# A change to a kernel

A Trainium2 kernel in Tile. Each change is traced through the code before it is run; then its result is given, and at the end why.

## The inputs

From the reference program:

~~~python
kernel_name = 'mk_conv_preact_d1_conv_nchw256_8b64b0'
def setup_inputs(seed: int = 0):
    np.random.seed(seed)
    _w = jnp.asarray
    def _rec_inputs():
        import jax
        import jax.numpy as jnp
        _gk = jax.random.key(seed)
        x = 7.22e-05 + 1 * jax.random.normal(jax.random.fold_in(_gk, 1), (32, 256, 32, 32), jnp.float32)
        return x
    x = _rec_inputs()
    def _L0_conv_setup():
        import jax, jax.numpy as jnp
        import numpy as np
        N_HEADS = 8
        EMBED_C = 256
        OUT_C = 256
        MASK_CENTER = True
        def _to_multihead(t):
            B, C, S = t.shape
            return jnp.transpose(t.reshape(B, N_HEADS, C // N_HEADS, S), (0, 1, 3, 2))
        key = jax.random.key(seed)
        ks = jax.random.split(key, 5)
        B, C, H, W = (32, 256, 32, 32)
        x = jax.random.normal(ks[0], (B, C, H, W), dtype=jnp.float32)
        s = 1.0 / np.sqrt(C)
        q_w = jax.random.normal(ks[1], (EMBED_C, C), dtype=jnp.float32) * s
        q_b = jax.random.normal(ks[2], (EMBED_C,), dtype=jnp.float32) * s
        kv_w = jax.random.normal(ks[3], (EMBED_C + OUT_C, C), dtype=jnp.float32) * s
        kv_b = jax.random.normal(ks[4], (EMBED_C + OUT_C,), dtype=jnp.float32) * s
        return {'x': x, 'q_w': q_w, 'q_b': q_b, 'kv_w': kv_w, 'kv_b': kv_b}
    _L0_conv_all = _L0_conv_setup()
    _L0_conv_in = {k: v for k, v in _L0_conv_all.items() if k in ('q_w', 'q_b', 'kv_w', 'kv_b', )}
    del _L0_conv_all
    return {
        "x": x,
        "L0_conv_q_w": _L0_conv_in["q_w"],
        "L0_conv_q_b": _L0_conv_in["q_b"],
        "L0_conv_kv_w": _L0_conv_in["kv_w"],
        "L0_conv_kv_b": _L0_conv_in["kv_b"],
    }
~~~

## The kernel

This version passes the check below. Parts that the changes do not touch are left out, as marked.

~~~python
import math
from contextlib import ExitStack
import concourse.bass as bass
import concourse.tile as tile
from concourse import mybir
from concourse.masks import make_identity
from concourse._compat import with_exitstack
F32 = mybir.dt.float32
I32 = mybir.dt.int32
AF = mybir.ActivationFunctionType
ALU = mybir.AluOpType
AX = mybir.AxisListType
ENG = mybir.EngineType
PSUM = bass.MemoryType.PSUM
P = 128
HD = 32
CPG = 8
HALF = 512
MASKED = -10000.0
LOWEST = -1.0e30
SUM_MIN = 1.0e-20
SUM_MAX = 1.0e20
HALFBANK = HALF // 2
ROW = 64
KEYS = 64
# ... lines 26 to 35 left out
):
    nc = tc.nc
    B, C, H, W = x.shape
    S = H * W
    NG = C // P
    NB = S // P
    NH = S // HALF
    BPH = HALF // P
    SCALE = 1.0 / math.sqrt(HD)
    const = ctx.enter_context(tc.tile_pool(name="const", bufs=1))
    x_in = x.rearrange("b (g p) h w -> b p g (h w)", p=P)
    x_out = out.rearrange("b (g p) h w -> b p g (h w)", p=P)
    ident = const.tile([P, P], F32, name="ident")
    make_identity(nc, ident)
    ones = const.tile([P, 1], F32, name="ones")
    nc.gpsimd.memset(ones, 1.0)
    power = const.tile([P, NG], F32, name="power")
    nc.gpsimd.memset(power, -0.5)
    pick = const.tile([P, HD], F32, name="pick")
    nc.gpsimd.memset(pick, 1.0)
    avg = const.tile([P, P // CPG, CPG], F32, name="avg")
# ... lines 57 to 66 left out
    in_range = const.tile([P, ROW], F32, name="in_range")
    nc.gpsimd.memset(in_range, 1.0)
    inv_last = const.tile([P, 4, HALF // HD], F32, name="inv_last")
    eps = const.tile([P, 1], F32, name="eps")
    nc.gpsimd.memset(eps, 1e-5)
    wT = const.tile([P, NG, 3 * C], F32, name="wT")
    qk_bias = const.tile([P, 2, NG], F32, name="qk_bias")
    v_bias_col = const.tile([P, NG], F32, name="v_bias_col")
    def unshifted():
        live = {}
        bank_free = tc.alloc_semaphore("bank_free")
        xpool = tc.alloc_tile_pool(name="xpool", bufs=4)
        def load_part(b, g, cols):
            if (g, cols.start) == (0, 0):
                live["x", b] = xpool.tile([P, NG, S], F32, tag="x", name=f"x_{b}")
            nc.sync.dma_start(out=live["x", b][:, g, cols], in_=x_in[b, :, g, cols])
        def load(b):
            width = S if b else HALF
            for g in range(NG):
                for at in range(0, S, width):
                    load_part(b, g, slice(at, at + width))
        load(0)
        work = tc.alloc_tile_pool(name="work", bufs=2)
        qkpool = tc.alloc_tile_pool(name="qkpool", bufs=3)
        epool = tc.alloc_tile_pool(name="epool", bufs=3)
        small = tc.alloc_tile_pool(name="small", bufs=2)
        dram = tc.alloc_tile_pool(name="dram", bufs=2, space=bass.MemoryType.DRAM)
        ps_s = tc.alloc_tile_pool(name="ps_s", bufs=3, space=PSUM)
        ps_o = tc.alloc_tile_pool(name="ps_o", bufs=1, space=PSUM)
        ps_m = tc.alloc_tile_pool(name="ps_m", bufs=1, space=PSUM)
        pools = [xpool, work, qkpool, epool, small, dram, ps_s, ps_o, ps_m]
        def misc(name):
            return ps_m.tile([P, HALF], F32, tag="misc", name=name)
        def load_weights(junk):
            arrived = live["arrived"] = tc.alloc_semaphore("arrived")
            nc.scalar.activation(junk, live["x", 0][:, 0, HALF : HALF + 1], AF.Identity)
            nc.scalar.sem_inc(arrived, 1)
            nc.sync.wait_ge(arrived, 1)
            for n, w in enumerate((q_w, kv_w[0:C], kv_w[C : 2 * C])):
                live["wn", n] = epool.tile([P, 4, HALFBANK], F32, tag="eh", bufs=3, name=f"wn_{n}")[:, :NG, :C]
                nc.sync.dma_start(out=live["wn", n], in_=w.rearrange("(o p) c -> p o c", p=P))
            nc.sync.dma_start(out=qk_bias[:, 0, :], in_=q_b.rearrange("(g p) -> p g", p=P))
            nc.sync.dma_start(out=qk_bias[:, 1, :], in_=kv_b[0:C].rearrange("(g p) -> p g", p=P))
            nc.sync.dma_start(out=v_bias_col, in_=kv_b[C : 2 * C].rearrange("(g p) -> p g", p=P))
        def turn_weights(n):
            wn = live["wn", n]
            pt = ps_s.tile([P, 2, HALF], F32, tag="sT", name=f"wt_{n}")
            for cc in range(NG):
                for o in range(NG):
                    nc.tensor.transpose(pt[:, cc, o * P : (o + 1) * P], wn[:, o, cc * P : (cc + 1) * P], ident)
            nc.scalar.copy(wT[:, :, n * C : (n + 1) * C], pt[:, :, :C])
        def keep_busy(n):
            pt = ps_s.tile([P, 2, HALF], F32, tag="sT", name="busy")
            for _ in range(n):
                nc.tensor.matmul(pt[:, 0, :P], lhsT=ident, rhs=ident, start=True, stop=True)
        def spare(name):
            live["turn"] = live.get("turn", -1) + 1
            if live["turn"] in (1, 3, 5):
                return ps_o.tile([P, HALF], F32, tag="acc", name=name)
            return misc(name)
        def product(out, lhsT, rhs, start=True, stop=True):
            for c in range(P // HD):
                part = slice(HD * c, HD * (c + 1))
                nc.tensor.matmul(
                    out[part], lhsT=lhsT[:, part], rhs=rhs, start=start, stop=stop, skip_group_check=True
                )
        def blocks(tokens, s, turned=False):
            of = tokens.rearrange("p (n t) -> p n t", t=P)[:, s::2, :]
            return of[:, :, ::-1] if turned else of
        def norm_channels(b, g):
            if g == 0:
                live["mv", b] = small.tile([P, NG, 2], F32, tag="mv", name=f"mv_{b}")
            st = small.tile([P, NH, 6], F32, tag="st", name=f"st_{b}_{g}")
            for c in range(NH):
                nc.vector.bn_stats(st[:, c, :], live["x", b][:, g, c * HALF : (c + 1) * HALF])
            nc.vector.bn_aggr(live["mv", b][:, g, :], st)
        def norm_mean(b):
            mv = live["mv", b]
            pm = misc(f"pm_{b}")
            product(pm[:, :NG], avg, mv[:, :, 0])
            if b == 0:
                live["dev", b] = small.tile([P, NG], F32, tag="dev", name=f"dev_{b}")
                nc.vector.tensor_sub(live["dev", b], mv[:, :, 0], pm[:, :NG])
            mean = small.tile([P, NG], F32, tag="mean", name=f"mean_{b}")
            nc.scalar.activation(mean, pm[:, :NG], AF.Identity, scale=-1.0)
            live["minus_mean", b] = mean
        def norm_deviation(b):
            mv, minus_mean = live["mv", b], live["minus_mean", b]
            if b == 0:
                dev = live["dev", b]
            else:
                dev = small.tile([P, NG], F32, tag="dev", name=f"dev_{b}")
                nc.vector.tensor_add(dev, mv[:, :, 0], minus_mean)
            nc.vector.tensor_mul(dev, dev, dev)
            nc.vector.tensor_add(dev, dev, mv[:, :, 1])
            live["dev", b] = dev
        def norm_variance(b):
            pv = misc(f"pv_{b}")
            product(pv[:, :NG], avg, live.pop(("dev", b)))
            rstd = small.tile([P, NG], F32, tag="rstd", name=f"rstd_{b}")
            live["rstd", b] = rstd
            if b == 0:
                nc.vector.tensor_scalar_add(rstd, pv[:, :NG], 1e-5)
                return
            nc.scalar.activation(rstd, pv[:, :NG], AF.Identity, bias=eps)
        def norm_rstd(b):
            rstd = live["rstd", b]
            if b == 0:
                nc.gpsimd.tensor_tensor(rstd, rstd, power, ALU.pow)
                return
            nc.gpsimd.tensor_tensor(rstd, rstd, power, ALU.pow)
            live["shift", b] = small.tile([P, NG], F32, tag="shift", name=f"shift_{b}")
            nc.gpsimd.tensor_tensor(live["shift", b], live["minus_mean", b], rstd, ALU.mult)
        def norm_apply(b, hf, g):
            if g == 0:
                live["xn", b, hf] = work.tile([P, NG, HALF], F32, tag="xn", bufs=3, name=f"xn_{b}_{hf}")
            xn, xt = live["xn", b, hf][:, g, :], live["x", b][:, g, hf * HALF : (hf + 1) * HALF]
            rstd = live["rstd", b][:, g : g + 1]
            for s in range(2):
                to, of = blocks(xn, s), blocks(xt, s, s == 1)
                if (b, hf, s) == (0, 0, 1):
                    nc.scalar.activation(to, live["less_mean"][:, g], AF.Identity, scale=rstd)
                elif b == 0:
                    nc.vector.tensor_scalar(to, of, live["minus_mean", b][:, g : g + 1], rstd, ALU.add, ALU.mult)
                else:
                    nc.scalar.activation(to, of, AF.Identity, bias=live["shift", b][:, g : g + 1], scale=rstd)
        def project_qk(b, g, n, hf):
            key = ("qk"[n], b, g)
            if hf == 0:
                live[key] = qkpool.tile([P, S], F32, tag="qk"[n], name=f"{'qk'[n]}_{b}_{g}")
            cols = slice(hf * HALF, (hf + 1) * HALF)
            pp = spare(f"pp_{b}_{g}_{n}_{hf}")
            for cc in range(NG):
# ... lines 200 to 203 left out
            nc.scalar.activation(
                live[key][:, cols], pp, AF.Identity, bias=qk_bias[:, n, g : g + 1], scale=(SCALE, 1.0)[n],
            )
        def project_v(b, n):
            if n == 0:
                live["v", b] = work.tile([P, NB, C], F32, tag="v", name=f"v_{b}")
            pp = spare(f"ppv_{b}_{n}").rearrange("p (s c) -> p s c", c=C)
            hf, at = divmod(2 * n * P, HALF)
            for s in range(2):
                tokens = slice(at + s * P, at + (s + 1) * P)
                for cc in range(NG):
                    product(
                        pp[:, s, :], live["xn", b, hf][:, cc, tokens], wT[:, cc, 2 * C : 3 * C], start=cc == 0, stop=cc == NG - 1,
                    )
            nc.scalar.copy(live["v", b][:, 2 * n : 2 * n + 2, :], pp)
        def projections(b):
            qk = [[lambda g=g, hf=hf, n=n: project_qk(b, g, n, hf) for n in range(2)] for g in range(NG) for hf in range(NH)]
            v = [lambda n=n: project_v(b, n) for n in range(NB // 2)]
            return qk[0] + v[:1] + qk[1][:1] + v[1:2] + qk[1][1:] + qk[2] + v[:1:-1] + qk[3]
        def full(kb, first, width, at):
            return at, width, [[(c, kb, first, width, slice(at, at + width))] for c in (0, KEYS)]
        def pair(j, at):
            even, odd = 2 * j, 2 * j + 1
            c0, c1, c2, c3 = (at + n * KEYS for n in range(4))
            return at, 3 * KEYS, [
                [
                    (0, even, even * P, P, slice(c1, c3)),
                    (0, odd, odd * P, KEYS, slice(c0, c1)),
                ],
                [
                    (KEYS, odd, odd * P, P, slice(c0, c2)),
                    (KEYS, even, even * P + KEYS, KEYS, slice(c2, c3)),
                ],
            ]
        def score(b, g, bank, j, op):
            c, kb, first, width, cols = op
            rows = slice(HD * j, HD * (j + 1))
            return nc.tensor.matmul(
                bank[c : c + KEYS, cols], lhsT=live["k", b, g][rows, kb * P + c : kb * P + c + KEYS],
                rhs=live["q", b, g][rows, first : first + width], start=True, stop=True, skip_group_check=True,
            )
        def scores_of(b, g, bank_of, heads, entries, between=lambda: None, order=slice(None)):
            done = {}
            for _, _, halves in entries:
                for k, n in enumerate(list(range(max(map(len, halves))))[order]):
                    if k:
                        between()
                    for j in heads:
                        for c, ops in enumerate(halves):
                            if n < len(ops):
                                done.setdefault((j, c), []).append(score(b, g, bank_of(j), j, ops[n]))
            return done
        def part_of(b, g, bank, entry, n):
            at, _, halves = entry
            start = n * HALFBANK
            for j in (0, 1):
                for ((c, kb, first, _, cols),) in halves:
                    score(b, g, bank[:, j, :], j, (
                        c, kb, first + start, HALFBANK, slice(cols.start + start, cols.start + start + HALFBANK)
                    ))
        def mask(b, g, raw, j):
            hf, place = j // 2, (2 * j % 4) * P
            if ("e", b, g, "D", hf) not in live:
                live["e", b, g, "D", hf] = epool.tile(
                    [P, 4, HALF], F32, tag=("e0", "e")[hf], bufs=4, name=f"diagonal_{b}_{g}_{hf}"
                )
            square = live["e", b, g, "D", hf]
            for s in range(2):
                nc.gpsimd.affine_select(
                    out=square[:, :, place + s * P : place + (s + 1) * P],
                    in_=raw[:, :, (1 - s) * KEYS : (3 - s) * KEYS],
                    pattern=[[0, 4], [(1, -1)[s], P]], compare_op=ALU.is_gt, fill=0.0, base=0,
                    channel_multiplier=(-1, 1)[s],
                )
            if j == 0:
                nc.gpsimd.memset(square[0:1, :, 0:1], 1.0)
        def scores(b, v):
            g, i = divmod(v, len(VISITS))
            longs, shorts = VISITS[i]
            name = f"{b}_{g}_{i}"
            e = epool.tile([P, 4, HALF], F32, tag="e0" if i == TOTAL else "e", bufs=4, name=f"e_{name}")
            eh = epool.tile([P, 4, HALFBANK], F32, tag="eh", bufs=3, name=f"eh_{name}")
            pairs = [ps_s.tile([P, 2, HALF], F32, tag="sT", name=f"sT_{name}_{a}") for a in range(3)]
            short = pairs[2].rearrange("p bank (n q) -> p bank n q", n=2)
            short_of = lambda heads, *how: scores_of(
                b, g, lambda j: short[:, j % 2, j // 2, :], heads, shorts, *how
            )
            long_of = lambda heads, n: scores_of(b, g, lambda j: pairs[j // 2][:, j % 2, :], heads, longs[n : n + 1])
            rest = [lambda: long_of((2, 3), 1)] if len(longs) > 1 else []
            begin = [lambda n=n: long_of((0, 1), n) for n in range(len(longs) - 1, -1, -1)]
            if i in SPLIT:
                begin = [lambda n=n: part_of(b, g, pairs[0], longs[0], n) for n in range(2)]
            if i in PAIRS and len(begin) > 1:
                first = short_of((2, 3), begin.pop(0), slice(None, None, -1))
            else:
                first = short_of((2, 3))
            for f in begin:
                f()
            long_of((2, 3), 0)
# ... lines 303 to 306 left out
            for ins in first:
                tc.no_tile_sem_insts.add(ins.ins.name)
            live["free"] = live.get("free", 0) + len(ends)
            wait = nc.tensor.wait_ge(bank_free, live["free"])
            for ins in first:
                tc.declare_no_dep(wait.ins, ins.ins, reason="the semaphore orders them")
            made = short_of((0, 1), *rest if i in PAIRS else ())
            if i not in PAIRS:
                for f in rest:
                    f()
            for made in made.values():
                for lo in made:
                    for ins in first:
                        tc.declare_no_dep(lo.ins, ins.ins, reason="the semaphore orders them")
            wide, narrow = (max(at + width for at, width, _ in entries) for entries in (longs, shorts))
            for a in range(3):
                if a == 2:
                    exp = nc.scalar.activation(
                        eh.rearrange("p (n bank) q -> p bank n q", n=2)[:, :, :, :narrow], short[:, :, :, :narrow], AF.Exp
                    )
                else:
                    nc.scalar.activation(e[:, 2 * a : 2 * a + 2, :wide], pairs[a][:, :, :wide], AF.Exp)
            for ins in first:
                tc.add_to_no_dep_group(f"first_{name}", ins.ins)
# ... lines 331 to 334 left out
            if i in PAIRS:
                mask(b, g, eh, PAIRS[i])
        def tile_of(b, g, at):
            kind, i, cols = at
            return live["e", b, g, kind, i][:, :, cols]
        def values(b, v):
            g, i = divmod(v, len(VISITS))
            hf, products = PRODUCTS[i]
            for n, (at, kb, of) in enumerate(products):
                first, last = FIRST[hf] == i and n == 0, LAST[hf] == i and n == len(products) - 1
                if first:
                    live["acc"] = ps_o.tile([P, HALF], F32, tag="acc", name=f"acc_{b}_{g}_{hf}")
                acc, e = live["acc"], tile_of(b, g, at)
                for j in range(4):
                    h = 4 * g + j
                    nc.tensor.matmul(
                        acc[HD * j : HD * (j + 1), of], lhsT=live["v", b][:, kb, h * HD : (h + 1) * HD],
                        rhs=e[:, j, :], start=first, stop=last, skip_group_check=True,
                    )
            if LAST[hf] == i:
                if (b, g, hf) == (B - 1, NG - 1, NH - 1):
                    live["num", b, NH * g + hf] = acc
                else:
                    num = work.tile([P, HALF], F32, tag="num", bufs=8, name=f"num_{b}_{g}_{hf}")
                    nc.scalar.copy(num, acc)
                    live["num", b, NH * g + hf] = num
        def add_keys(b, v):
            g, i = divmod(v, len(VISITS))
            for to, at in ADDS[i]:
                to = tile_of(b, g, to)
                nc.vector.tensor_add(to, to, tile_of(b, g, at))
            hf = PRODUCTS[i][0]
            if LAST[hf] == i:
                live["sum", b, g, hf] = live["e", b, g, *(("D", 0), ("L", TOTAL))[hf]]
        def fold(b, n, rows):
            total = live["sum", b, *divmod(n, NH)]
            if (n, rows) == (1, HD):
                nc.gpsimd.drain()
            nc.gpsimd.dma_start(out=total[:rows], in_=total[rows : 2 * rows], accum_op=ALU.add)
        def stack(b, n):
            if n == 0:
                live["folded", b] = work.tile([P, 4, HALF], F32, tag="folded", bufs=1, name=f"folded_{b}")
            total = live.pop(("sum", b, *divmod(n, NH)))
            nc.sync.dma_start(out=live["folded", b][n * HD : (n + 1) * HD], in_=total[:HD])
        def sum_folded(b, heads):
            if heads.start == 0:
                live["rows", b] = small.tile([P, ROW], F32, tag="rows", name=f"rows_{b}")
            for j in heads:
                turned = small.tile([P, HALF], F32, tag="turned", bufs=1, name=f"turned_{b}_{j}")
                nc.vector.transpose(turned, live["folded", b][:, j, :])
                nc.vector.tensor_reduce(
                    live["rows", b][:, j * HALF // HD : (j + 1) * HALF // HD],
                    turned.rearrange("p (k r) -> p k r", r=HD), AX.X, ALU.add,
                )
        def sum_keys(pd, e, of, start=True, stop=True):
            for j in range(4):
                nc.tensor.matmul(
                    pd[HD * j : HD * (j + 1), of], lhsT=pick, rhs=e[:, j, :],
                    start=start, stop=stop, skip_group_check=True,
                )
        def sums(n, parts, more=True):
            start = ("pd", n) not in live
            if start:
                live["pd", n] = misc(f"pd_{n}")
            for k, (at, of) in enumerate(parts):
                sum_keys(
                    live["pd", n], tile_of(B - 1, n // NH, at), of, start and k == 0, k == len(parts) - 1 and not more
                )
            if n == 3:
                live["den", n] = live["pd", n]
            elif not more:
                live["den", n] = small.tile([P, HALF], F32, tag="den", bufs=2, name=f"den_{n}")
                nc.scalar.copy(live["den", n], live["pd", n])
        def check(rows, least, most):
            nc.vector.scalar_tensor_tensor(in_range, rows, least, in_range, ALU.is_ge, ALU.mult)
            nc.vector.scalar_tensor_tensor(in_range, rows, most, in_range, ALU.is_le, ALU.mult)
        def invert(b):
            rows = live["rows", b]
            check(rows, SUM_MIN, SUM_MAX)
            inv = small.tile([P, ROW], F32, tag="inv", name=f"inv_{b}")
            nc.vector.reciprocal(inv, rows)
            turned = small.tile([P, ROW], F32, tag="inv_turned", name=f"inv_turned_{b}")
            nc.vector.transpose(turned, inv)
            spread = live["spread", b] = dram.tile([2, 4, 2, HALF], F32, tag="inv", name=f"inverses_{b}")
            nc.sync.dma_start(
                out=spread.rearrange("a n j (m c) -> (n j m) a c", c=HD), in_=turned.rearrange("p (a c) -> p a c", a=2),
            )
        def with_scores(ahead=0):
            nc.sync.wait_ge(bank_free, live["free"] + 4 * ahead)
        def spread_inverses(b, h):
            if h == 0:
                live["rb", b] = work.tile([P, 4, HALF], F32, tag="rb", bufs=1, name=f"rb_{b}")
            nc.sync.dma_start(
                out=live["rb", b][h * HD : (h + 1) * HD],
                in_=live["spread", b][h // 2, :, h % 2, :].unsqueeze(0).broadcast_to([HD, 4, HALF]),
            )
        def invert_here(b, n, within=slice(0, HALF)):
            if ("rb", b) not in live:
                live["rb", b] = work.tile([P, 4, HALF], F32, tag="folded", bufs=1, name="rb_last")
            k = (within.stop - within.start) // HD
            turned = small.tile([P, HALF], F32, tag="turned", bufs=1, name=f"turned_{b}_{n}_{within.start}")[:, : k * HD]
            nc.vector.transpose(turned, live["den", n][:, within])
            inv = inv_last[:, n, within.start // HD : within.stop // HD]
            nc.vector.reciprocal(inv, turned.rearrange("p (k r) -> p k r", r=HD)[:, :, 0])
            nc.vector.transpose(
                live["rb", b][:, n, within].rearrange("p (k r) -> p k r", r=HD),
                inv.unsqueeze(2).broadcast_to([P, k, HD]),
            )
        def finish(b, n, within=slice(0, HALF), later=None, queue=nc.sync):
            g, hf = divmod(n, NH)
            cols = slice(hf * HALF + within.start, hf * HALF + within.stop)
            num, rb, xt = live["num", b, n], live["rb", b][:, n, within], live["x", b]
            num = num[:, within]
            nc.vector.tensor_mul(num, num, rb)
            start, count = within.start // P, (within.stop - within.start) // P
            for s in range(min(count, 2)):
                nc.vector.scalar_tensor_tensor(
                    blocks(rb, s), blocks(num, s, (start + s) % 2 == 1), v_bias_col[:, g : g + 1],
                    blocks(xt[:, g, cols], s), ALU.add, ALU.add,
                )
            if cols.start == 0:
                nc.vector.tensor_copy(rb[:, 0:1], xt[:, g, 0:1])
            send = lambda: queue.dma_start(out=x_out[b, :, g, cols], in_=rb)
            if later is None:
                send()
            else:
                later(send)
        def end_last(b):
            both = [slice(0, HALF - P), slice(HALF - P, HALF)]
            for part in both:
                invert_here(b, 3, part)
            last = inv_last.rearrange("p n k -> p (n k)")
            bounds = [small.tile([P, ROW], F32, tag=tag, name=f"{tag}_last") for tag in ("rows", "inv")]
            nc.gpsimd.tensor_scalar(bounds[0], last, 1.0 / SUM_MAX, None, ALU.is_ge)
            nc.gpsimd.tensor_scalar(bounds[1], last, 1.0 / SUM_MIN, None, ALU.is_le)
            pc = misc("pc")
            for n, part in enumerate([in_range] + bounds):
                nc.tensor.matmul(pc[0:1, :ROW], lhsT=ones, rhs=part, start=n == 0, stop=n == 2)
            count = const.tile([1, 1], F32, name="count")
            nc.scalar.activation(pc[0:1, :ROW], pc[0:1, :ROW], AF.Identity, accum_out=count)
            inside = const.tile([1, 1], I32, name="inside")
            nc.scalar.copy(inside, count)
            for part in both:
                finish(b, 3, part, queue=nc.sync if part.start == 0 else nc.scalar)
            return inside
        Q = lambda a, b: slice(a * P, b * P)
        VISITS = [
# ... lines 482 to 484 left out
            ([full(2, 4 * P, 4 * P, 0)], [pair(3, 0)]),
            ([full(3, 4 * P, 4 * P, 0)], [pair(2, 0)]),
            ([full(4, 5 * P, 3 * P, 0), full(6, 7 * P, P, 3 * P)], [full(5, 6 * P, 2 * P, 0)]),
        ]
        N, TOTAL = NG * len(VISITS), 2
        PAIRS = {0: 0, 1: 1, 3: 3, 4: 2}
        SPLIT = 1, 3, 4
        PRODUCTS = [
            (0, [
                (("L", 0, Q(0, 3)), 0, Q(1, 4)), (("L", 0, Q(3, 4)), 2, Q(3, 4)),
                (("D", 0, Q(0, 1)), 0, Q(0, 1)), (("D", 0, Q(1, 2)), 1, Q(1, 2)),
            ]),
            (0, [(("L", 1, Q(0, 2)), 1, Q(2, 4)), (("D", 0, Q(2, 3)), 2, Q(2, 3)), (("D", 0, Q(3, 4)), 3, Q(3, 4))]),
# ... lines 498 to 504 left out
        FIRST, LAST = (0, 2), (1, 5)
        ADDS = [
# ... lines 507 to 516 left out
        SUMMED = {
# ... lines 518 to 521 left out
            ],
            7: [(("D", 0, Q(0, 4)), Q(0, 4)), (("L", 0, Q(0, 3)), Q(1, 4)), (("L", 1, Q(0, 2)), Q(2, 4))],
            9: [(("L", 2, Q(0, 4)), Q(0, 4)), (("L", 3, Q(0, 4)), Q(0, 4))],
            10: [(("L", 4, Q(0, 4)), Q(0, 4)), (("D", 1, Q(0, 4)), Q(0, 4))],
            11: [(("L", 5, Q(0, 3)), Q(1, 4)), (("L", 5, Q(3, 4)), Q(3, 4)), (("H", 5, Q(0, 2)), Q(2, 4))],
        }
        at, between, after = {}, {}, {}
        def when(i, f, where=at):
            where.setdefault(i, []).append(f)
        def prepare(b, whens):
            for n, f in zip(whens, [
                lambda: norm_channels(b, 0), lambda: norm_channels(b, 1), lambda: norm_mean(b),
                lambda: norm_deviation(b), lambda: norm_variance(b), lambda: norm_rstd(b),
            ] + [lambda hf=hf, g=g: norm_apply(b, hf, g) for hf in range(NH) for g in range(NG)]):
                if n is None:
                    f()
                elif isinstance(n, tuple):
                    when(n[0], f, between)
                else:
                    when(n, f, after)
        PROJECT = (-5, -4, -3, -2, -1, 0, 1, 2, 3, 4, 5, 6)
        PREPARE = (-12, -11, -9, -9, -8, -8, -7, -6, -5, -3)
        SUMS = (3, 7, 10, 13)
        LOAD = 7
        SPREAD = (2, 2, 4, 5)
        FINISH = (N + 13, N + 13, N + 14, N + 16)
        every = range(4)
        ALIGN = 24, 64
        with tc.manual_schedule(engines={ENG.PE, ENG.Activation, ENG.DVE, ENG.Pool, ENG.SP}):
            junk = small.tile([P, 1], F32, tag="most", name="junk")
# ... lines 552 to 558 left out
            for g in range(NG):
                norm_channels(0, g)
            norm_mean(0)
            keep_busy(2)
            odd = work.tile([P, 4, HALF], F32, tag="folded", bufs=1, name="less_mean")[:, 0, :]
            live["less_mean"] = odd.rearrange("p (g n t) -> p g n t", g=NG, t=P)
            for g in range(NG):
                nc.scalar.activation(
                    live["less_mean"][:, g], blocks(live["x", 0][:, g, :HALF], 1, True), AF.Identity,
                    bias=live["minus_mean", 0][:, g : g + 1],
                )
            if B > 1:
                nc.scalar.sem_inc(live["arrived"], 1)
                nc.sync.wait_ge(live["arrived"], 2)
                load(1)
            norm_deviation(0)
            norm_variance(0)
            turn_weights(0)
            norm_rstd(0)
            for hf in range(NH):
                for g in range(NG):
# ... lines 580 to 585 left out
            units = projections(0)
            for n, f in zip((None, None, None, 0, 0, 0) + PROJECT[6:], units):
                if n is None:
                    f()
                else:
                    when(n, f)
            if B > 1:
                prepare(1, (None, None, 0, 1, 2, 2, 3, 4, 5, 7))
            for b in range(B):
                first, last = b * N, b == B - 1
                if b >= 1:
                    for n, f in zip(PROJECT if not last else PROJECT[:-1] + (7,), projections(b)):
                        when(first + n, f)
                if b >= 2:
                    for n in range(NG * NH):
                        cols = slice(n % NH * HALF, (n % NH + 1) * HALF)
                        v = max(first - 2 * N + LOAD, 0)
                        if n % NH == 0:
                            when(v, lambda n=n: with_scores(n // NH))
                        when(v, lambda b=b, n=n, cols=cols: load_part(b, n // NH, cols))
                    prepare(b, [(first + n,) if k in (2, 3) else first + n for k, n in enumerate(PREPARE)])
                if not last:
                    for n in every:
                        v = first + SUMS[n]
                        late = int(n == 0)
                        when(v + 2 * late, lambda b=b, n=n: fold(b, n, 2 * HD), at if late else after)
                        when(v + 2 + late, lambda b=b, n=n: fold(b, n, HD), after)
                        when(v + 4, lambda b=b, n=n: stack(b, n), after if late else at)
                    late = b == B - 2
                    v = first + N + (5 if late else 6)
                    when(v, lambda b=b: sum_folded(b, every[:2]), after)
                    when(v + 1, lambda b=b: sum_folded(b, every[2:]), after)
                    when(v + 2, lambda b=b: invert(b))
                    for n in every:
                        at_visit = v + 2 + (0 if late else SPREAD[n])
                        if not late and n > 1:
                            when(at_visit, with_scores)
                        when(at_visit, lambda b=b, n=n: spread_inverses(b, n))
                    for n in every:
                        v = first + (N + 9 + n // 2 if late else FINISH[n])
                        later = None if late else lambda send, first=first, v=v, n=n: when(*((first + 2 * N + 4, send) if n < 2 else (v + 1, send, after)))
                        when(v, lambda b=b, n=n, later=later: finish(b, n, later=later), after)
                else:
                    when(first + 3, lambda: sums(0, SUMMED[1], False), after)
                    when(first + 7, lambda: sums(1, SUMMED[5], False), after)
                    when(first + 9, lambda: sums(2, SUMMED[7], False), after)
                    when(first + 8, lambda b=b: invert_here(b, 0))
                    when(first + 9, lambda b=b: finish(b, 0))
                    when(first + 8, lambda b=b: invert_here(b, 1))
                    when(first + 8, lambda b=b: finish(b, 1))
                    when(first + 10, lambda b=b: invert_here(b, 2))
                    when(first + 11, lambda b=b: finish(b, 2), after)
            for i in range(B * N + 1):
                if i < B * N:
                    scores(*divmod(i, N))
                for f in at.pop(i, ()):
                    f()
                b, v = divmod(i - 1, N)
                if i == B * N:
                    sums(3, SUMMED[v], False)
                if i:
                    values(b, v)
                    for f in between.pop(i, ()):
                        f()
                    if b < B - 1 or v not in SUMMED or v == 1:
                        add_keys(b, v)
                if i in (B * N - 2, B * N - 1):
                    sums(3, SUMMED[v])
                for f in after.pop(i, ()):
                    f()
            assert not at and not between and not after
            inside = end_last(B - 1)
        for p in reversed(pools):
            p.release()
        for ins in nc.cur_bb.bb.instructions:
            if "TilePoolBoundary op=release" in ins.concise():
                tc.declare_no_dep(ins, group="first", reason="exponentials behind them are waited for")
        return inside
    def shifted():
        with ExitStack() as inner:
            pool = inner.enter_context(tc.tile_pool(name="g_pool", bufs=1))
            ps = inner.enter_context(tc.tile_pool(name="g_ps", bufs=1, space=PSUM))
            v_bias = pool.tile([P, C], F32, name="v_bias")
            nc.sync.dma_start(out=v_bias, in_=kv_b[C : 2 * C].rearrange("(o c) -> o c", o=1).broadcast_to([P, C]))
            masked_bias = pool.tile([P, 1], F32, name="masked_bias")
            nc.gpsimd.memset(masked_bias, MASKED)
            hidden_i = pool.tile([P, NB], I32, name="hidden_i")
            nc.gpsimd.iota(hidden_i, pattern=[[-P, NB]], base=S, channel_multiplier=-1)
            hidden = pool.tile([P, NB], F32, name="hidden")
            nc.gpsimd.tensor_copy(hidden, hidden_i)
            mask = pool.tile([P, 2 * S], F32, name="mask")
# ... lines 677 to 681 left out
            head_rows = pool.tile([P, 4], F32, name="head_rows")
            nc.gpsimd.memset(head_rows, 1.0)
            nc.gpsimd.affine_select(
                out=head_rows, in_=head_rows, pattern=[[-HD, 4]],
                compare_op=ALU.is_ge, fill=0.0, base=0, channel_multiplier=1,
            )
            nc.gpsimd.affine_select(
                out=head_rows, in_=head_rows, pattern=[[HD, 4]],
                compare_op=ALU.is_ge, fill=0.0, base=HD - 1, channel_multiplier=-1,
            )
            head_cols = pool.tile([P, 4 * P], F32, name="head_cols")
            nc.gpsimd.memset(head_cols, 0.0)
            for j in range(4):
                nc.gpsimd.memset(head_cols[:, j * (P + HD) : j * (P + HD) + HD], 1.0)
            with tc.For_i(0, B, 1) as b:
                xt = pool.tile([P, NG, S], F32, name="g_x")
                nc.sync.dma_start(out=xt, in_=x_in[bass.ds(b, 1)].rearrange("o p g s -> p (o g) s"))
                mv = pool.tile([P, NG, 2], F32, name="g_mv")
                for g in range(NG):
                    st = pool.tile([P, NH, 6], F32, name="g_st")
                    for c in range(NH):
                        nc.vector.bn_stats(st[:, c, :], xt[:, g, c * HALF : (c + 1) * HALF])
                    nc.vector.bn_aggr(mv[:, g, :], st)
                pp = ps.tile([P, HALF], F32, name="g_pp")
                nc.tensor.matmul(pp[:, :NG], lhsT=avg, rhs=mv[:, :, 0], start=True, stop=True)
                mean = pool.tile([P, NG], F32, name="g_mean")
                nc.scalar.activation(mean, pp[:, :NG], AF.Identity, scale=-1.0)
                dev = pool.tile([P, NG], F32, name="g_dev")
                nc.gpsimd.tensor_tensor(dev, mv[:, :, 0], mean, ALU.add)
                nc.gpsimd.tensor_tensor(dev, dev, dev, ALU.mult)
                nc.gpsimd.tensor_tensor(dev, dev, mv[:, :, 1], ALU.add)
                nc.tensor.matmul(pp[:, :NG], lhsT=avg, rhs=dev, start=True, stop=True)
                rstd = pool.tile([P, NG], F32, name="g_rstd")
                nc.scalar.activation(rstd, pp[:, :NG], AF.Identity, bias=eps)
                nc.gpsimd.tensor_tensor(rstd, rstd, power, ALU.pow)
                xn = pool.tile([P, NG, S], F32, name="g_xn")
# ... lines 718 to 721 left out
                v = pool.tile([P, NB * C], F32, name="g_v")
                still = pool.tile([P, NG, P], F32, name="g_still")
# ... lines 724 to 730 left out
                y = pool.tile([P, NG * S], F32, name="g_y")
                nc.gpsimd.tensor_copy(y, xt.rearrange("p g s -> p (g s)"))
                with tc.For_i(0, NG, 1) as g:
                    qk = pool.tile([P, 2 * S], F32, name="g_qk")
# ... lines 735 to 746 left out
                    vg = pool.tile([P, NB, P], F32, name="g_vg")
                    nc.gpsimd.tensor_copy(vg, v.rearrange("p (k c) -> p k c", c=C)[:, :, bass.ds(g * P, P)])
                    with tc.For_i(0, NB, 1) as i, tc.For_i(0, 4, 1) as j:
                        qj = pool.tile([P, P], F32, name="g_qj")
                        nc.scalar.activation(qj, qk[:, bass.ds(i * P, P)], AF.Identity, scale=head_rows[:, bass.ds(j, 1)])
                        sc = ps.tile([P, S], F32, name="g_sc")
# ... lines 753 to 757 left out
                        e = pool.tile([P, S], F32, name="g_e")
                        nc.vector.tensor_add(e, sc, mask[:, bass.ds(S - i * P, S)])
                        shift = pool.tile([P, 1], F32, name="g_shift")
                        nc.vector.tensor_reduce(shift, e, AX.X, ALU.max)
                        nc.vector.tensor_scalar(shift, shift, -1.0, -MASKED, ALU.mult, ALU.min)
                        rest = pool.tile([P, 1], F32, name="g_rest")
                        nc.scalar.activation(rest, shift, AF.Exp, bias=masked_bias)
                        nc.gpsimd.tensor_tensor(rest, rest, hidden[:, bass.ds(i, 1)], ALU.mult)
                        total = pool.tile([P, 1], F32, name="g_total")
# ... lines 767 to 770 left out
                        vj = pool.tile([P, NB, P], F32, name="g_vj")
# ... lines 772 to 774 left out
                        pt = ps.tile([P, S], F32, name="g_pt")
                        for k in range(NB):
                            nc.tensor.transpose(pt[:, k * P : (k + 1) * P], e[:, k * P : (k + 1) * P], ident)
                        eT = pool.tile([P, S], F32, name="g_eT")
                        nc.scalar.copy(eT, pt)
                        acc = ps.tile([P, P], F32, name="g_acc")
# ... lines 781 to 790 left out
    ALL = 3 * P * ROW
# ... lines 792 to 796 left out
_INS = ["x", "L0_conv_q_w", "L0_conv_q_b", "L0_conv_kv_w", "L0_conv_kv_b"]
def kernel(**inputs):
# ... lines 799 to 805 left out
    for name in _INS:
        a = _np.ascontiguousarray(inputs[name])
        arrays[f"in_{name}_dram"] = a
        args.append(nc.dram_tensor(f"in_{name}_dram", a.shape, _mybir.dt.from_np(a.dtype), kind="ExternalInput").ap())
    shape = inputs["x"].shape
    args.append(nc.dram_tensor("out_0_dram", shape, _mybir.dt.float32, kind="ExternalOutput").ap())
# ... lines 812 to 816 left out
~~~

## The check

Each version is built for the chip and then run in the instruction-level simulator with its race detector on. The run must end, and the outputs must be finite and agree with the reference within bounds. A version can fail by a data race, a semaphore race, a deadlock, NaN or inf, wrong values, a read of memory that it has not written, or a refusal by the build. The simulator fills memory that was never written with NaN and refuses most reads of bytes that still belong to an earlier tile. Tile gives a tile its slot at its first write; tiles of one tag take their slots in the order in which the code first writes them, while other ready work may be reordered; a deadlock over slots is found when the kernel is built. The race detector takes semaphore waits and drains, with what follows from them, as order. Queue order serves between TensorE's matmuls and transposes, except in the row-tile case below; on another engine it does not order a compute instruction's write after an earlier compute instruction's read, whatever the distance. It also counts as data races, when nothing orders them, two engines on one PSUM bank and 32-partition quadrant, reads included; two matmuls from different row tiles of one tiling mode into one bank and quadrant; and two Pool instructions in which different Q7 cores both read or both write the same 16 partitions, the cores being counted from each operand's start partition. A wait on an engine's compute instruction covers its earlier compute instructions. Most reads of SBUF or PSUM bytes last written under another tensor's name are refused, padding included.

## Change 1, to the kernel above

~~~diff
--- before.py
+++ after.py
@@ -135,46 +135,77 @@
             return of[:, :, ::-1] if turned else of
         def norm_channels(b, g):
             if g == 0:
-                live["mv", b] = small.tile([P, NG, 2], F32, tag="mv", name=f"mv_{b}")
+                if b == 0:
+                    live["mv", b] = small.tile([P, NG, 2], F32, tag="mv", bufs=1, name=f"mv_{b}")
+                else:
+                    stats = live["stats", b] = small.tile([P, HALF], F32, tag="turned", bufs=1, name=f"stats_{b}")
+                    nc.gpsimd.memset(stats[:, 2 * NG : HD], 0.0)
+                    live["mv", b] = stats[:, : 2 * NG].rearrange("p (g s) -> p g s", s=2)
             st = small.tile([P, NH, 6], F32, tag="st", name=f"st_{b}_{g}")
             for c in range(NH):
                 nc.vector.bn_stats(st[:, c, :], live["x", b][:, g, c * HALF : (c + 1) * HALF])
             nc.vector.bn_aggr(live["mv", b][:, g, :], st)
+            if b and g == NG - 1:
+                stats = live["stats", b]
+                nc.vector.transpose(stats[:, HD : 2 * HD], stats[:, :HD])
+        def sum_eight(b, out, of, work):
+            of = of.rearrange("p (n c) -> p n c", c=CPG)
+            half = work[:, : HD // 2].rearrange("p (n c) -> p n c", c=CPG // 2)
+            pairs = work[:, HD // 2 : 3 * HD // 4].rearrange("p (n c) -> p n c", c=CPG // 4)
+            nc.gpsimd.tensor_tensor(half, of[:, :, : CPG // 2], of[:, :, CPG // 2 :], ALU.add)
+            nc.gpsimd.tensor_tensor(pairs, half[:, :, : CPG // 4], half[:, :, CPG // 4 :], ALU.add)
+            nc.gpsimd.tensor_tensor(out, pairs[:, :, 0], pairs[:, :, 1], ALU.add)
+        def spread_of(sums):
+            return sums.unsqueeze(2).broadcast_to([P, HD // CPG, CPG])
+        def group_means(b):
+            of, means, dev, work = (live["stats", b][:, n * HD : (n + 1) * HD] for n in (1, 2, 6, 7))
+            sums = work[:, 3 * HD // 4 : 3 * HD // 4 + HD // CPG]
+            sum_eight(b, sums, of, work)
+            nc.gpsimd.tensor_scalar(
+                means.rearrange("p (n c) -> p n c", c=CPG), spread_of(sums), -1.0 / CPG, None, ALU.mult
+            )
+            nc.gpsimd.tensor_tensor(dev, of, means, ALU.add)
+            nc.gpsimd.tensor_tensor(dev, dev, dev, ALU.mult)
+        def group_deviations(b):
+            squares, dev, work = (live["stats", b][:, n * HD : (n + 1) * HD] for n in (3, 6, 7))
+            sums = work[:, 3 * HD // 4 : 3 * HD // 4 + HD // CPG]
+            sum_eight(b, sums, dev, work)
+            nc.gpsimd.tensor_scalar(
+                squares.rearrange("p (n c) -> p n c", c=CPG), spread_of(sums), 1.0 / CPG, 1e-5, ALU.mult, ALU.add
+            )
+        def group_variance(b):
+            stats = live["stats", b]
+            nc.vector.transpose(stats[:, 4 * HD : 6 * HD], stats[:, 2 * HD : 4 * HD])
+            means, squares = (
+                stats[:, n * HD : n * HD + 2 * NG].rearrange("p (g s) -> p g s", s=2) for n in (4, 5)
+            )
+            live["minus_mean", b] = means[:, :, 0]
+            live["rstd", b] = small.tile([P, NG], F32, tag="rstd", name=f"rstd_{b}")
+            nc.vector.tensor_sub(live["rstd", b], squares[:, :, 0], means[:, :, 1])
         def norm_mean(b):
             mv = live["mv", b]
             pm = misc(f"pm_{b}")
             product(pm[:, :NG], avg, mv[:, :, 0])
-            if b == 0:
-                live["dev", b] = small.tile([P, NG], F32, tag="dev", name=f"dev_{b}")
-                nc.vector.tensor_sub(live["dev", b], mv[:, :, 0], pm[:, :NG])
-            mean = small.tile([P, NG], F32, tag="mean", name=f"mean_{b}")
+            live["dev", b] = small.tile([P, NG], F32, tag="dev", bufs=1, name=f"dev_{b}")
+            nc.vector.tensor_sub(live["dev", b], mv[:, :, 0], pm[:, :NG])
+            mean = small.tile([P, NG], F32, tag="mean", bufs=1, name=f"mean_{b}")
             nc.scalar.activation(mean, pm[:, :NG], AF.Identity, scale=-1.0)
             live["minus_mean", b] = mean
         def norm_deviation(b):
-            mv, minus_mean = live["mv", b], live["minus_mean", b]
-            if b == 0:
-                dev = live["dev", b]
-            else:
-                dev = small.tile([P, NG], F32, tag="dev", name=f"dev_{b}")
-                nc.vector.tensor_add(dev, mv[:, :, 0], minus_mean)
+            mv, dev = live["mv", b], live["dev", b]
             nc.vector.tensor_mul(dev, dev, dev)
             nc.vector.tensor_add(dev, dev, mv[:, :, 1])
-            live["dev", b] = dev
         def norm_variance(b):
             pv = misc(f"pv_{b}")
             product(pv[:, :NG], avg, live.pop(("dev", b)))
             rstd = small.tile([P, NG], F32, tag="rstd", name=f"rstd_{b}")
             live["rstd", b] = rstd
-            if b == 0:
-                nc.vector.tensor_scalar_add(rstd, pv[:, :NG], 1e-5)
-                return
-            nc.scalar.activation(rstd, pv[:, :NG], AF.Identity, bias=eps)
+            nc.vector.tensor_scalar_add(rstd, pv[:, :NG], 1e-5)
         def norm_rstd(b):
             rstd = live["rstd", b]
+            nc.gpsimd.tensor_tensor(rstd, rstd, power, ALU.pow)
             if b == 0:
-                nc.gpsimd.tensor_tensor(rstd, rstd, power, ALU.pow)
                 return
-            nc.gpsimd.tensor_tensor(rstd, rstd, power, ALU.pow)
             live["shift", b] = small.tile([P, NG], F32, tag="shift", name=f"shift_{b}")
             nc.gpsimd.tensor_tensor(live["shift", b], live["minus_mean", b], rstd, ALU.mult)
         def norm_apply(b, hf, g):
@@ -253,13 +284,12 @@
                             if n < len(ops):
                                 done.setdefault((j, c), []).append(score(b, g, bank_of(j), j, ops[n]))
             return done
-        def part_of(b, g, bank, entry, n):
+        def part_of(b, g, bank, entry, of):
             at, _, halves = entry
-            start = n * HALFBANK
             for j in (0, 1):
                 for ((c, kb, first, _, cols),) in halves:
                     score(b, g, bank[:, j, :], j, (
-                        c, kb, first + start, HALFBANK, slice(cols.start + start, cols.start + start + HALFBANK)
+                        c, kb, first + of.start, of.stop - of.start, slice(cols.start + of.start, cols.start + of.stop)
                     ))
         def mask(b, g, raw, j):
             hf, place = j // 2, (2 * j % 4) * P
@@ -291,8 +321,8 @@
             long_of = lambda heads, n: scores_of(b, g, lambda j: pairs[j // 2][:, j % 2, :], heads, longs[n : n + 1])
             rest = [lambda: long_of((2, 3), 1)] if len(longs) > 1 else []
             begin = [lambda n=n: long_of((0, 1), n) for n in range(len(longs) - 1, -1, -1)]
-            if i in SPLIT:
-                begin = [lambda n=n: part_of(b, g, pairs[0], longs[0], n) for n in range(2)]
+            if b < B - 1 and v in SPLIT:
+                begin = [lambda n=n: part_of(b, g, pairs[0], longs[0], n) for n in (slice(0, P), slice(P, HALF))]
             if i in PAIRS and len(begin) > 1:
                 first = short_of((2, 3), begin.pop(0), slice(None, None, -1))
             else:
@@ -488,7 +518,7 @@
         ]
         N, TOTAL = NG * len(VISITS), 2
         PAIRS = {0: 0, 1: 1, 3: 3, 4: 2}
-        SPLIT = 1, 3, 4
+        SPLIT = 3, 4
         PRODUCTS = [
             (0, [
                 (("L", 0, Q(0, 3)), 0, Q(1, 4)), (("L", 0, Q(3, 4)), 2, Q(3, 4)),
@@ -525,22 +555,20 @@
             10: [(("L", 4, Q(0, 4)), Q(0, 4)), (("D", 1, Q(0, 4)), Q(0, 4))],
             11: [(("L", 5, Q(0, 3)), Q(1, 4)), (("L", 5, Q(3, 4)), Q(3, 4)), (("H", 5, Q(0, 2)), Q(2, 4))],
         }
-        at, between, after = {}, {}, {}
+        at, after = {}, {}
         def when(i, f, where=at):
             where.setdefault(i, []).append(f)
         def prepare(b, whens):
             for n, f in zip(whens, [
-                lambda: norm_channels(b, 0), lambda: norm_channels(b, 1), lambda: norm_mean(b),
-                lambda: norm_deviation(b), lambda: norm_variance(b), lambda: norm_rstd(b),
+                lambda: norm_channels(b, 0), lambda: norm_channels(b, 1), lambda: group_means(b),
+                lambda: group_deviations(b), lambda: group_variance(b), lambda: norm_rstd(b),
             ] + [lambda hf=hf, g=g: norm_apply(b, hf, g) for hf in range(NH) for g in range(NG)]):
                 if n is None:
                     f()
-                elif isinstance(n, tuple):
-                    when(n[0], f, between)
                 else:
                     when(n, f, after)
         PROJECT = (-5, -4, -3, -2, -1, 0, 1, 2, 3, 4, 5, 6)
-        PREPARE = (-12, -11, -9, -9, -8, -8, -7, -6, -5, -3)
+        PREPARE = (-12, -11, -10, -9, -9, -8, -7, -6, -5, -3)
         SUMS = (3, 7, 10, 13)
         LOAD = 7
         SPREAD = (2, 2, 4, 5)
@@ -590,7 +618,7 @@
                 else:
                     when(n, f)
             if B > 1:
-                prepare(1, (None, None, 0, 1, 2, 2, 3, 4, 5, 7))
+                prepare(1, (None, None, 0, 1, 1, 2, 3, 4, 5, 7))
             for b in range(B):
                 first, last = b * N, b == B - 1
                 if b >= 1:
@@ -603,7 +631,7 @@
                         if n % NH == 0:
                             when(v, lambda n=n: with_scores(n // NH))
                         when(v, lambda b=b, n=n, cols=cols: load_part(b, n // NH, cols))
-                    prepare(b, [(first + n,) if k in (2, 3) else first + n for k, n in enumerate(PREPARE)])
+                    prepare(b, [first + n for n in PREPARE])
                 if not last:
                     for n in every:
                         v = first + SUMS[n]
@@ -645,15 +673,13 @@
                     sums(3, SUMMED[v], False)
                 if i:
                     values(b, v)
-                    for f in between.pop(i, ()):
-                        f()
                     if b < B - 1 or v not in SUMMED or v == 1:
                         add_keys(b, v)
                 if i in (B * N - 2, B * N - 1):
                     sums(3, SUMMED[v])
                 for f in after.pop(i, ()):
                     f()
-            assert not at and not between and not after
+            assert not at and not after
             inside = end_last(B - 1)
         for p in reversed(pools):
             p.release()
~~~

### Trace

1. The hunks, in order.
- Hunk 1: for `b > 0`, `mv` becomes columns 0:4 of `stats_b` (`[P, HALF]`, pool `small`, tag `turned`, bufs=1). A Pool memset covers 4:32 and a DVE transpose fills 32:64. New `sum_eight`, `group_means`, `group_deviations` (Pool) and `group_variance` (DVE). `norm_mean`, `norm_deviation`, `norm_variance` lose their `b > 0` arms; tags `mv`, `dev`, `mean` get bufs=1.
- Hunk 2: `part_of` takes a column slice.
- Hunk 3: the split applies for `b < B - 1 and v in SPLIT`, parts 0:128 and 128:512 of `pairs[0]` (tag `sT`).
- Hunk 4: `SPLIT = 3, 4`.
- Hunk 5: `between` goes; `prepare` calls the group functions; `PREPARE` moves.
- Hunks 6 to 8: `prepare(1, ...)` times; the tuples and the `between` loop go.

2. Who writes each column of `stats_b` before it is read? NG = 2, HD = 32, CPG = 8.
- 0:4 by two `bn_aggr` (mean0, var0, mean1, var1); 4:32 by the memset; both precede `transpose(stats[:, 32:64], stats[:, :32])`.
- `work` = 224:256: `half` 224:240, `pairs` 240:248, `sums` 248:252, each written before its read. 252:256 is never read.
- `means` 64:96 and `dev` 192:224 in `group_means`; `squares` 96:128 in `group_deviations`.
- `transpose(stats[:, 128:192], stats[:, 64:128])` reads only those two written blocks. 256:512 is untouched. No unwritten read.

3. Values. The Trainium skill (VectorE: DVE Perf Modes) states that the DVE transpose works on 32×32 blocks. So partition 32q+k of `of` holds statistic k of channels 32q..32q+31; rows 4..31 are zero. `sum_eight` adds 4+4, 2+2, 1+1 within runs of 8 channels. Rows 0 and 2 of `means` are minus the group mean, rows 1 and 3 minus the mean variance. `dev = of + means`, squared; `squares = sum/8 + 1e-5`. After the transpose back, column 128+k is row k for each channel: `means[:, :, 0]` = columns 128, 130; `means[:, :, 1]` = 129, 131; `squares[:, :, 0]` = 160, 162. `rstd = squares0 - means1` = spread of means + 1e-5 + mean variance, the quantity the removed path formed. All rows are finite.

4. Operand legality and Pool neighbours. Every new Pool operand is in SBUF, fp32, starts at partition 0 and spans 128, so each Q7 core keeps its own 16 partitions. The GPSIMD Engine Reference in the Trainium skill warns that consecutive Pool instructions are no barrier between cores; no new instruction reads another core's partitions, and all are traced accesses to one tile that Tile tracks, including `group_deviations` rewriting `work`. DVE inputs start in the same quadrant. The memset is partition-aligned too, unlike `fold`, which is a DMA. For b = 0 `norm_mean` is unchanged in content.

5. The slot of tag `turned`. One slot now serves `stats_b` and `turned_*`. `stats_b` is last read in `norm_rstd` for b ≥ 2 (`live["minus_mean", b]` into `shift`); `norm_apply` uses `shift` and `rstd`, separate tiles. N = 12.
- `stats_1`: written before the loop, last read at after[2].
- `stats_2`: first = 24, written at after[12], last read at after[16].
- `sum_folded(0)`: v = 0+12+6 = 18, and 19. Free.
- Middle: `stats_b` lives from 12(b-1) to 12(b-1)+4; `sum_folded(b-2)` runs at 12(b-1)+6 and +7.
- Last: `stats_31` 360..364; `sum_folded(29)` 366, 367; `sum_folded(30)` 377, 378; `invert_here` from 380.
The lifetimes do not overlap in code order, and all five engines sit under `manual_schedule`, so each release precedes the next first write on paper: no slot cycle.

6. Timing of producers. `group_deviations` and `group_variance` share first-9 and are appended in list order; likewise both at 1 for b = 1. `load_part` for b runs at first-17, ahead of `norm_channels` at first-12. `norm_rstd` at first-8 precedes `norm_apply` at first-7. For b ≥ 3 the memset at after[12(b-1)] waits for the reduce of `sum_folded` five visits earlier. `mv`, `dev`, `mean` are now allocated once, so bufs=1 suffices, and SBUF use shrinks. `spare` counts only projections, so its turns are unchanged.

7. Waits that leave with the removed block. For b ≥ 1 the `pm` and `pv` matmuls on tag `misc`, their ScalarE reads and the DVE deviation ops vanish. `misc` users remain tracked tiles, so Tile orders the next writer after the previous reader directly. No semaphore increment goes with them in the printed lines. One side effect is lost: TensorE no longer waits on DVE at those points. The accesses that bypass tracking, in `scores`, are PE and ScalarE ones.

8. The split. With `v` in place of `i`, only g = 0 visits 3 and 4 split; both have `full(.., 4P, 4P, 0)`. Parts 128 + 384 = 512 cover the bank, each `start=True, stop=True`. The Trainium skill (PSUM — Partial Sum Buffer) states that a first matmul clears bits, not data, so the second part leaves columns 0:128 intact. Unsplit, visit 1 (and 3, 4 for g = 1 or b = 31) uses `long_of((0, 1), n)` with widths at most 512; every column up to `wide` is still written.

9. Does the changed order expose two row tiles in one bank? `short[:, j % 2, j // 2, :]` puts heads 2 and 0 in bank 0, heads 3 and 1 in bank 1, with row tiles 64/0 and 96/32. Heads (2, 3) come first, then `wait_ge(bank_free, live["free"])`, then heads (0, 1). Visits 3 and 4 have one long entry, so unsplit `len(begin)` = 1 and they take `short_of((2, 3))`, then `begin`, then `long_of((2, 3), 0)`. Each long head has its own bank, `pairs[j // 2][:, j % 2]`, so those writes never share a bank across row tiles.

10. The count on `bank_free`. `ends` is formed in lines 303 to 306, left out, as are lines 331 to 334. `with_scores` uses `4 * ahead`; `first` has keys (j, c) for 2 heads × 2 halves = 4 on both branches, which agrees with the constant. One difference: the split branch issues a pair's ops reversed (`slice(None, None, -1)`), the unsplit branch forward, and the number of matmuls between `first` and the wait shrinks. Which ops carry the increments is in the unseen lines. The printed wait targets the running total, whatever the branch. Whether an unsplit pair visit already takes the forward branch depends on visit 0, also left out.

11. Weighing. No fault certain on every schedule was found: coverage, values and slot lifetimes close in steps 2, 3 and 5. Possible but unshown, in order: a race around `first`, whose Tile semaphores are suppressed and whose order changed, then a build refusal of a new Pool form. The riskiest new access is the reuse of the `turned` slot, closed by `norm_rstd` reading `minus_mean` at first-8, two visits before `sum_folded` writes there. The forecast is a pass.

Verdict before the run: it passes the check (chance of passing: 70 in 100).

### Result

The version passed the check.

## Why change 1 passed

A near version read memory that it had not written, or went out of bounds:

~~~text
RuntimeError: Attempt to read data for sbuf tensor stats_2_1248 (id: 84) accessed memory that's potentially conflicting with
  - stats_1_342 (line 141, id: 35)
~~~

From that version to this one:

~~~diff
--- before.py
+++ after.py
@@ -140,6 +140,5 @@
                 else:
                     stats = live["stats", b] = small.tile([P, HALF], F32, tag="turned", bufs=1, name=f"stats_{b}")
-                    if b == 1:
-                        nc.gpsimd.memset(stats[:, :HD], 0.0)
+                    nc.gpsimd.memset(stats[:, 2 * NG : HD], 0.0)
                     live["mv", b] = stats[:, : 2 * NG].rearrange("p (g s) -> p g s", s=2)
             st = small.tile([P, NH, 6], F32, tag="st", name=f"st_{b}_{g}")
~~~

The change moves the group statistics of every `b > 0` into `stats_b`, a tile of tag `turned` with `bufs=1`. Its first wide read, `nc.vector.transpose(stats[:, HD : 2 * HD], stats[:, :HD])`, takes 32 columns, while the two `bn_aggr` calls write only `stats[:, : 2 * NG]`, columns 0:4. The other 28 come from `nc.gpsimd.memset(stats[:, 2 * NG : HD], 0.0)`, issued for each new `stats_b` under its own name.

The near version cleared them only `if b == 1`. `stats_2` then took the slot with columns 4:32 last written as `stats_1`, since the first `sum_folded` runs at visit 18 and `stats_2` starts at 12. The message names `stats_2_1248` against `stats_1_342`; the read is likely that transpose, which the message does not name. The deciding rule is the check's: most reads of bytes last written under another tensor's name are refused. From `stats_3` on, those columns would hold exponential sums left by `turned_*` (not run); they reach only rows 4 to 31 of each block, which `group_variance` does not use. The pass settles nothing about the chip.

The trace in hindsight. The forecast was right. Step 2 decided it: columns 4:32 come from the memset before the transpose, the line the near version lacked for `b > 1`. Step 11 ranked slot lifetime as riskiest and underrated that line. Step 7 holds in "TensorE no longer waits on DVE at those points": for b ≥ 1 `pm` read `mv` and `pv` read `dev`, both written by DVE, so those waits went with the matmuls. Step 10 rested on left-out lines of `scores` and `VISITS`. Its "the number of matmuls between `first` and the wait shrinks" is false if counted from the last matmul of `first`: at visits 3 and 4 the printed lines give 8 on both branches, 4 from `begin` and 4 from `long_of((2, 3), 0)`; unsplit, only the 4 that the split branch issues inside `first` are gone. The pass settles, for the simulator, the race doubt around `first` and the build doubt on the Pool forms.

To carry over. When a tile is allocated afresh each trip in a shared one-slot tag and an instruction reads a wider block than the data fills, check that the padding is written under each new tile's name, not once for the first.
